# A change to a kernel

A Trainium2 kernel in raw Bass. Each change is traced through the code before it is run; then its result is given, and at the end why.

## The inputs

From the reference program:

~~~python
kernel_name = 'mk_flamingo_gated_d2_seqx_r4_2f54d1'
~~~

The reference program's inputs, by name, type and shape:

~~~text
x: float32 [8, 256, 512]
ctx_2048: float32 [8, 256, 512]
mask_Bx1xSxS_fk0: float32 [8, 1, 256, 256]
g_xattn: float32 [2]
g_ffn: float32 [2]
L0_ffn_gate_w: float32 [64, 512]
L0_ffn_w_gate: float32 [64, 352, 512]
L0_ffn_w_up: float32 [64, 352, 512]
L0_ffn_w_down: float32 [64, 512, 352]
L0_ffn_sh_gate: float32 [704, 512]
L0_ffn_sh_up: float32 [704, 512]
L0_ffn_sh_down: float32 [512, 704]
L1_xattn_Wq: float32 [512, 512]
L1_xattn_Wk: float32 [512, 512]
L1_xattn_Wv: float32 [512, 512]
L1_xattn_Wo: float32 [512, 512]
L1_xattn_gate: float32 [1, 32, 1, 1]
L1_ffn_router_weight: float32 [8, 512]
L1_ffn_router_bias: float32 [8]
L1_ffn_gate_up_proj: float32 [8, 512, 1024]
L1_ffn_gate_up_proj_bias: float32 [8, 1024]
L1_ffn_down_proj: float32 [8, 512, 512]
L1_ffn_down_proj_bias: float32 [8, 512]
~~~

## The kernel

This version passes the check below. Parts that the changes do not touch are left out, as marked.

~~~python
import concourse.bass as bass
from concourse import mybir
from contextlib import ExitStack
F32 = mybir.dt.float32
U32 = mybir.dt.uint32
F32R = mybir.dt.float32r
ALU = mybir.AluOpType
ACT = mybir.ActivationFunctionType
AX = mybir.AxisListType
ds = bass.ds
P = 128
B, S, D = 8, 256, 512
T = B * S
TT = T // P
ST = S // P
# ... lines 16 to 19 left out
CT = CAP // P
# ... lines 21 to 27 left out
NTOK = 512
NH, HD = 32, 16
E1, I1, K1 = 8, 512, 2
JT = 3
JC = JT * P
# ... lines 33 to 38 left out
class Serial:
    def __init__(self, eng, sem, base, steps):
        self.eng, self.sem, self.base, self.steps, self.n = eng, sem, base, steps, 0
    def __call__(self, ins):
        self.n += 1
        ins.then_inc(self.sem, 1)
        self.eng.wait_ge(self.sem, self.base + self.n)
    def later(self, ins):
        self.n += 1
        ins.then_inc(self.sem, 1)
    def all(self):
        self.eng.wait_ge(self.sem, self.base + self.n)
    def close(self):
        assert self.n == self.steps, self.n
class Phase:
# ... lines 54 to 58 left out
    def ps(self, name, shape):
        return self.ctx.enter_context(self.nc.psum_tensor(self.prefix + name, shape, F32))
# ... lines 61 to 71 left out
def row(x, i):
    return x[:, ds(i, 1), :].rearrange("p o d -> p (o d)")
# ... lines 74 to 78 left out
ROW_STATS = 2 * TT
# ... lines 80 to 86 left out
        ph = Phase(nc, ctx, "i_")
# ... lines 88 to 108 left out
def layer0_attention(nc, t, d):
    scale = D ** -0.5
    with ExitStack() as ctx:
        ph = Phase(nc, ctx, "a_")
# ... lines 113 to 125 left out
        stats_ready, rstd_ready, q_ready, score_ready, bias_ready, prob_ready = ph.sems(
            "stats_ready rstd_ready q_ready score_ready bias_ready prob_ready")
        ctx_scaled, out_ready, x_added, batch_done, dve_step, pool_step, zero_ready = ph.sems(
# ... lines 129 to 146 left out
        def _(dve):
# ... lines 148 to 150 left out
            steps = 2 * DC
            with dve.Fori(0, B // 2) as j:
                for p in range(2):
# ... lines 154 to 168 left out
                    for s in range(ST):
                        dve.wait_ge(out_ready, ST * b + s + 1)
                        xs = row(t.x, ST * b + s)
# ... lines 172 to 190 left out
        def _(pe):
            pe.sem_inc(x_added, ST)
            with pe.Fori(0, B // 2) as j:
                for p in range(2):
# ... lines 195 to 197 left out
                    for e in range(DC):
                        for s in range(ST):
                            mm = pe.matmul(score[e][:, :], cn[p][:, s, e * P:(e + 1) * P], q[p][:, s, :], start=(s == 0), stop=(s == ST - 1))
                        mm.then_inc(score_ready, 1)
                    for s in range(ST):
                        pe.wait_ge(x_added, ST * b + s + 1)
                        for e in range(DC):
                            if s == 0:
                                pe.wait_ge(ctx_scaled, DC * b + e + 1)
                            mm = pe.matmul(out[s][:, :], cts[p][:, e, s * P:(s + 1) * P], prob[p][:, e, :], start=(e == 0), stop=(e == DC - 1))
                        mm.then_inc(out_ready, 1)
def transposed_tile(pe, psum, src, t):
    for c in range(DC):
        mm = pe.transpose(psum[:, c * P:(c + 1) * P], src[:, c * P:(c + 1) * P], t.ident[:, :])
# ... lines 212 to 230 left out
def route_and_share(nc, t, d):
    W = E0 + 2
    NF = len(FTS)
    NS = NTOK // P
    with ExitStack() as ctx:
        ph = Phase(nc, ctx, "r_")
# ... lines 237 to 269 left out
        exp_asked, exp_ready, chosen_ready, counted, placed, loads_ready, routed, dve_step, pool_step = ph.sems(
            "exp_asked exp_ready chosen_ready counted placed loads_ready routed dve_step pool_step")
        addr_ready, staged, tiles_staged, gate_done, up_done, silu_ready, h_ready, out_done, x_added = ph.sems(
# ... lines 273 to 311 left out
        def _(act):
            def copy_tile(i, p):
# ... lines 314 to 316 left out
                act.activation(xts[p][:, :], tp[p][:, :], ACT.Copy).then_inc(xts_ready, 1)
            def copy_logits(i, p):
                act.wait_ge(logit_ready, 2 + i + 1)
                act.activation(row(logit, i), lg[p][:, 0:E0], ACT.Copy).then_inc(logit_out, 1)
# ... lines 321 to 329 left out
            act.activation(logit[:, :, :], logit[:, :, :], ACT.Exp).then_inc(exp_ready, 1)
# ... lines 331 to 337 left out
        def _(dve):
            row_stats(dve, Serial(dve, dve_step, 0, ROW_STATS), t, stats6)
            dve.sem_inc(stats_ready, 1)
            dve.wait_ge(rstd_ready, 1)
            with dve.Fori(0, TT // 2) as j:
                for p in range(2):
# ... lines 344 to 346 left out
                    dve.tensor_scalar(xns[p][:, :], row(t.x, i), t.mv_at(i, 0), t.rstd_at(i), ALU.subtract, ALU.mult).then_inc(xn_ready, 1)
            dve.sem_inc(h_ready, 2)
            dve.sem_inc(x_added, 2)
            def hidden(n, k):
# ... lines 351 to 354 left out
                dve.tensor_tensor(h[0:m, k, :], sg[k % 2][0:m, :], pu[k % 2][0:m, :], ALU.mult).then_inc(h_ready, 1)
            def add(n, s):
                dve.wait_ge(out_done, n * NS + s + 1)
                xs = row(t.x, n * NS + s)
                dve.scalar_tensor_tensor(out=xs, in0=po[s % 2][:, :], scalar=t.gates[:, 1:2], in1=xs,
                                         op0=ALU.mult, op1=ALU.add).then_inc(x_added, 1)
# ... lines 361 to 366 left out
            dve.wait_ge(exp_ready, 1)
# ... lines 368 to 380 left out
            for i in range(1, TT + 1):
                ins = dve.tensor_tensor(chosen_before[:, i, :], chosen_before[:, i - 1, :], chosen[:, i - 1, :], ALU.add)
# ... lines 383 to 396 left out
            dve.sem_inc(placed, 1)
# ... lines 398 to 426 left out
        def _(pe):
            pe.sem_inc(tp_ready, 2)
            pe.sem_inc(logit_ready, 2)
# ... lines 430 to 434 left out
            def logits(i, p, first=False):
# ... lines 436 to 438 left out
                for c in range(DC):
                    mm = pe.matmul(lg[p][:, 0:E0], xts[p][:, c * P:(c + 1) * P], gate_wt[:, c, :], start=(c == 0), stop=(c == DC - 1))
                mm.then_inc(logit_ready, 1)
# ... lines 442 to 453 left out
            def up(n, k):
                f, m = FTS[k]
                pe.wait_ge(h_ready, n * NF + k + 1)
                for w, psum, done in ((wg, pg, gate_done), (wu, pu, up_done)):
                    for c in range(DC):
                        mm = pe.matmul(psum[k % 2][0:m, :], w[:, c, f:f + m], t.xt[:, c, ds(n * NTOK, NTOK)], start=(c == 0), stop=(c == DC - 1))
                    mm.then_inc(done, 1)
            def down(n):
                pe.wait_ge(h_ready, n * NF + NF + 2)
                for s in range(NS):
                    pe.wait_ge(x_added, n * NS + s + 1)
                    for k, (f, m) in enumerate(FTS):
                        mm = pe.matmul(po[s % 2][:, :], h[0:m, k, s * P:(s + 1) * P], wd[0:m, k, :], start=(k == 0), stop=(k == NF - 1))
                    mm.then_inc(out_done, 1)
# ... lines 468 to 473 left out
            for i in range(0, TT, TT // 2):
                pe.matmul(count[:, i:i + TT // 2, :], t.before[:, :], chosen[:, i:i + TT // 2, :], start=True, stop=False)
                mm = pe.matmul(count[:, i:i + TT // 2, :], t.ones[:, :], chosen_before[:, i:i + TT // 2, :], start=False, stop=True)
            mm.then_inc(counted, 1)
# ... lines 478 to 485 left out
def experts(nc, t, d):
    with ExitStack() as ctx:
        ph = Phase(nc, ctx, "e_")
        NF = len(FT0)
# ... lines 490 to 492 left out
        xs = [ph.sb(f"xs{p}", [P, CT, D]) for p in range(2)]
# ... lines 494 to 497 left out
        tp = [ph.ps(f"tp{p}", [P, D]) for p in range(2)]
        pg = [ph.ps(f"pg{p}", [P, D]) for p in range(2)]
        pu = [ph.ps(f"pu{p}", [P, D]) for p in range(2)]
        po = [ph.ps(f"po{p}", [P, D]) for p in range(2)]
# ... lines 502 to 516 left out
        def _(sp):
            with sp.Fori(0, E0 // 2) as j:
# ... lines 519 to 526 left out
        def _(pool):
            pool.sem_inc(tp_ready, 2 * CT)
            with pool.Fori(0, E0 // 2) as j:
                for p in range(2):
                    e = 2 * j + p
                    def body(n):
                        pool.wait_ge(tp_ready, CT * (e + 1))
                        pool.dma_start(xs[p][:, 0:n, :], d["slots"][ds(e * CAP, n * P), :].rearrange("(s p) d -> p s d", p=P)).then_inc(xs_in[p], 16)
                    by_load(pool, e, body)
        @block.scalar
        def _(act):
            def copy_rows(e, p):
                def body(n):
                    for s in range(n):
                        u = CT * e + s
                        act.wait_ge(tp_ready, 2 * CT + u + 1)
                        act.activation(xt[p][:, :, s * P:(s + 1) * P], tp[(CT * p + s) % 2][:, :].rearrange("p (c s) -> p c s", c=DC),
                                       ACT.Copy).then_inc(xt_ready, rest(n, s))
# ... lines 545 to 560 left out
            with act.Fori(0, E0 // 2 - 1) as j:
# ... lines 562 to 573 left out
        def _(dve):
            dve.sem_inc(h_ready, 2)
            dve.sem_inc(eo_ready, 2)
            def hidden_and_out(j, p, first=False):
                e = 2 * j + p
                def body(n):
                    for k, (f, m) in enumerate(FT0):
# ... lines 581 to 584 left out
                        dve.tensor_tensor(h[p][0:m, k, 0:n * P], sg[q][0:m, 0:n * P], pu[q][0:m, 0:n * P], ALU.mult).then_inc(h_ready, 1)
                    if not first:
# ... lines 587 to 591 left out
            for p in range(2):
                hidden_and_out(0, p, first=True)
            with dve.Fori(1, E0 // 2) as j:
# ... lines 595 to 597 left out
        def _(pe):
            pe.sem_inc(out_done, 2 * CT)
            pe.sem_inc(xt_ready, 2)
            def transposes(j, e, p):
                def body(n):
                    pe.wait_ge(xs_in[p], 16 * (j + 1))
                    for s in range(n):
                        pe.wait_ge(xt_ready, CT * e + s + 1)
                        transposed_tile(pe, tp[(CT * p + s) % 2], xs[p][:, s, :], t).then_inc(tp_ready, rest(n, s))
                by_load(pe, e, body)
            def up(j, e, p):
                def body(n):
                    pe.wait_ge(weights_in[p], 16 * (2 + NF) * (j + 1))
                    pe.wait_ge(xt_ready, 2 + CT * (e + 1))
                    for k, (f, m) in enumerate(FT0):
# ... lines 613 to 615 left out
                        for c in range(DC):
                            mm = pe.matmul(pg[q][0:m, 0:n * P], wg[p][:, c, f:f + m], xt[p][:, c, 0:n * P], start=(c == 0), stop=(c == DC - 1))
                        mm.then_inc(gate_done, 1)
                        for c in range(DC):
                            mm = pe.matmul(pu[q][0:m, 0:n * P], wu[p][:, c, f:f + m], xt[p][:, c, 0:n * P], start=(c == 0), stop=(c == DC - 1))
                        mm.then_inc(up_done, 1)
                by_load(pe, e, body)
            def down(e, p):
                def body(n):
                    pe.wait_ge(h_ready, 2 + NF * (e + 1))
                    for s in range(n):
                        pe.wait_ge(eo_ready, CT * e + s + 1)
                        for k, (f, m) in enumerate(FT0):
                            mm = pe.matmul(po[(CT * p + s) % 2][:, :], h[p][0:m, k, s * P:(s + 1) * P], wd[p][0:m, k, :], start=(k == 0), stop=(k == NF - 1))
                        mm.then_inc(out_done, rest(n, s))
                by_load(pe, e, body)
            transposes(0, 0, 0)
            with pe.Fori(0, E0 // 2 - 1) as j:
# ... lines 634 to 644 left out
def combine(nc, t, d, prefix, choices):
    with ExitStack() as ctx:
        ph = Phase(nc, ctx, prefix)
# ... lines 648 to 655 left out
        def _(pool):
            pool.tensor_scalar(low[:, :, :], t.addr[:, :, :], 1.0, None, ALU.max).then_inc(addr_ready, 1)
            pool.wait_ge(addr_ready, 1)
            pool.tensor_scalar(addr_f[:, :, :], low[:, :, :], -1.0, None, ALU.add).then_inc(addr_ready, 1)
            pool.wait_ge(addr_ready, 2)
            with pool.Fori(0, TT // 2) as j:
                for p in range(2):
                    i = 2 * j + p
                    pool.wait_ge(y_used, choices * (i + 1))
                    pool.tensor_copy(frm[p][:, :], row(addr_f, i)).then_inc(staged, 1)
                    pool.wait_ge(staged, i + 1)
                    pool.sem_inc(tiles_staged, 1)
# ... lines 668 to 672 left out
        def _(dve):
            dve.sem_inc(y_used, 2 * choices)
            with dve.Fori(0, TT // 2) as j:
                for p in range(2):
                    i = 2 * j + p
                    dve.wait_ge(gathered[p], 16 * choices * (j + 1))
                    for k in range(choices):
                        xs = row(t.x, i)
                        w = t.weight[:, ds(i, 1), k:k + 1].rearrange("p o k -> p (o k)")
                        dve.scalar_tensor_tensor(out=xs, in0=y[p][:, k, :], scalar=w, in1=xs, op0=ALU.mult, op1=ALU.add).then_inc(y_used, 1)
# ... lines 683 to 685 left out
        ph = Phase(nc, ctx, "m_")
# ... lines 687 to 693 left out
            layer0_attention(nc, t, d)
            route_and_share(nc, t, d)
        experts(nc, t, d)
        combine(nc, t, d, "c_", K0)
def layer1_attention(nc, t, d):
    NU = ST * NH // 2
    NM = NH // 8
# ... lines 701 to 706 stand in the diff
    with ExitStack() as ctx:
        ph = Phase(nc, ctx, "q_")
        stats6 = ph.sb("stats6", [P, TT, 6])
        wq = ph.sb("wq", [P, DC, D])
        wk = ph.sb("wk", [P, DC, D])
        wv = ph.sb("wv", [P, DC, D])
        wo = ph.sb("wo", [P, NG, D])
        rope = ph.sb("rope", [P, 2, S])
        rep = ph.sb("rep", [P, 2, 2, 4, P], F32R)
        head_gate = ph.sb("head_gate", [P, NH // 2, 4])
        mask = ph.sb("mask", [P, ST, S])
        cxt = ph.sb("cxt", [P, DC, S])
        qs = ph.sb("qs", [P, NH // 2, S], F32R)
        ks = ph.sb("ks", [P, NH // 2, 2 * S], F32R)
        vv = ph.sb("vv", [P, KT, NH, HD])
        masked = ph.sb("masked", [P, 2, 2, S])
# ... lines 723 to 725 left out
        total = [ph.sb(f"total{p}", [P, 4]) for p in range(2)]
        share = [ph.sb(f"share{p}", [P, 4]) for p in range(2)]
        norm = [ph.sb(f"norm{p}", [P, 4]) for p in range(2)]
        prob = [ph.sb(f"prob{p}", [P, 2, 2 * S]) for p in range(NP)]
        probt, probt_at = [], []
        for p in range(2):
            probt_at.append(nc.sbuf_base)
            probt.append(ph.sb(f"probt{p}", [P, 4, KT, S]))
        turned, straight = ([x[:, k, :, :] for x in probt] for k in range(2))
        part_bytes = NM * S * 4
        high, low = ([nc.alloc_sbuf_tensor_at(f"q_{name}{p}", [P, NM, S], F32R, offset=probt_at[p] + k * part_bytes) for p in range(2)]
                     for name, k in (("high", 2), ("low", 3)))
        ots = ph.sb("ots", [P, NG, S])
# ... lines 739 to 746 stand in the diff
            "q_done k_done ak_done v_done av_done q_turned k_turned q_split k_split ak_high ak_split v_ready")
        rep_in, rep_ready, stack_done, stacked_act, stacked_dve = ph.sems("rep_in rep_ready stack_done stacked_act stacked_dve")
        score_ready, mask_used, top_ready, exp_ready, norm_ready, prob_ready, tps_ready, probt0_ready, probt1_ready, value_done = ph.sems(
            "score_ready mask_used top_ready exp_ready norm_ready prob_ready tps_ready probt0_ready probt1_ready value_done")
        ot_copied, out_ready, x_added, dve_step, pool_step, norm_seen, dve_seen = ph.sems("ot_copied out_ready x_added dve_step pool_step norm_seen dve_seen")
        block = ctx.enter_context(nc.Block())
        def stack_tiles(c):
            kind, m, a = c // 8, c // 4 % 2 * 2, c % 4
            dst = (qs[:, :, :], ks[:, :, 0:S], ks[:, :, S:2 * S])[kind]
            return kind, m, a, dst[:, 4 * m + a:4 * m + a + 5:4, :]
        def unit(u):
            g, s, pr = u // 4, u // 2 % 2, u % 2
            return g, s, pr, 2 * g + pr
        def value_parts(i):
# ... lines 761 to 767 stand in the diff
                sp.dma_start(w[:, :, :], d[n].rearrange("(c p) n -> p c n", p=P)).then_inc(weights_in, 16)
            sp.dma_start(wo[:, :, :], d["wo"]).then_inc(weights_in, 16)
            sp.dma_start(rope[:, :, :], d["rope"]).then_inc(weights_in, 16)
            sp.dma_start(probt[0][:, 0:2, :, :].rearrange("p a k s -> p (a k s)"), d["rep"]).then_inc(rep_in, 16)
            sp.dma_start(head_gate[:, :, :], d["head_gate"]).then_inc(weights_in, 16)
            def load(b):
                sp.dma_start(cxt[:, :, :], d["ctx_t"][ds(b, 1), :, :].rearrange("o (c p) s -> p (o c) s", p=P)).then_inc(ctx_in, 16)
# ... lines 775 to 778 left out
            with sp.Fori(1, B) as b:
# ... lines 780 to 784 left out
        def _(pool):
            pool.wait_ge(stats_ready, 1)
            row_rstd(pool, Serial(pool, pool_step, 0, 2), t)
            pool.sem_inc(rstd_ready, 1)
            with pool.Fori(0, B) as b:
                for u in range(NU):
                    pool.wait_ge(norm_ready, b * NU + u + 1)
                    pool.sem_inc(norm_seen, 1)
                    for k in range(4):
                        half = prob[u % NP][:, k % 2, (k // 2) * S:(k // 2 + 1) * S]
                        pool.tensor_scalar(half, half, norm[u % 2][:, k:k + 1], 1.0, ALU.mult, ALU.mult).then_inc(prob_ready, 1)
        @block.scalar
        def _(act):
            act.wait_ge(weights_in, 6 * 16)
            act.activation(head_gate[:, :, 2:4], head_gate[:, :, 2:4], ACT.Tanh).then_inc(gates_ready, 1)
            def prologue(b):
                for s in range(ST):
# ... lines 802 to 808 stand in the diff
                def values(k):
                    act.activation(vv[:, k, :, :], score[1 - k // ST][:, k % ST, :].rearrange("p (h d) -> p h d", d=HD), ACT.Copy).then_inc(v_ready, 1)
                for c in range(0, 8, 2):
                    stack(c)
                act.wait_ge(ak_done, b + 1)
                act.wait_ge(stack_done, NR * b + 8)
                act.activation(high[0][:, :, :], score[0][:, :, :].rearrange("p a (m s) -> p (a m) s", s=S), ACT.Copy).then_inc(ak_high, 1)
                act.wait_ge(v_done, b + 1)
                for k in range(ST):
                    values(k)
                for c in range(8, 16, 2):
                    stack(c)
                act.wait_ge(av_done, b + 1)
                for k in range(ST, KT):
                    values(k)
                for c in range(16, NR, 2):
                    stack(c)
                for i in range(NU + LT + 2):
                    if i == NU + LT - 1:
                        if not last:
                            prologue(b + 1)
                    v = i - LT
                    if 0 <= v < NU:
                        act.wait_ge(tps_ready, b * NU + v + 1)
                        g, s, pr, pair = unit(v)
                        if g >= 2 and v % 4 == 0:
                            act.wait_ge(value_done, b * NG + g - 1)
                        act.activation(probt[g % 2][:, 2 * pr + 1, :, s * P:(s + 1) * P], tps[:, 1, :].rearrange("p (n q) -> p n q", q=P), ACT.Copy).then_inc(probt1_ready, 1)
                    if i < NU:
                        act.wait_ge(top_ready, b * NU + i + 1)
                        if i >= NP:
                            act.wait_ge(tps_ready, b * NU + i - NP + 1)
                        for k in range(4):
                            src = masked[:, i % 2, k, :] if k < 2 else score[i % 2][:, k - 2, S:2 * S]
                            act.activation(prob[i % NP][:, k % 2, (k // 2) * S:(k // 2 + 1) * S], src, ACT.Exp,
                                           bias=ntop[i % 2][:, k:k + 1], accum_out=total[i % 2][:, k:k + 1]).then_inc(exp_ready, 1)
# ... lines 845 to 852 stand in the diff
        def _(dve):
            row_stats(dve, Serial(dve, dve_step, 0, ROW_STATS), t, stats6)
            dve.sem_inc(stats_ready, 1)
            dve.wait_ge(gates_ready, 1)
            step = Serial(dve, dve_step, ROW_STATS, 1)
            step(dve.memset(head_gate[:, :, 0:2], 1.0))
            dve.wait_ge(rep_in, 16)
            dve.tensor_copy(rep[:, :, :, :, :].rearrange("p a b c q -> p (a b c q)"), probt[0][:, 0:2, :, :].rearrange("p a k s -> p (a k s)")).then_inc(rep_ready, 1)
            dve.wait_ge(rep_ready, 1)
            dve.wait_ge(rstd_ready, 1)
            steps = 2 * 4 + 4 * NU
            def normalise(b):
                for s in range(ST):
                    dve.tensor_scalar(xns[:, s, :], row(t.x, ST * b + s), t.mv_at(ST * b + s, 0), t.rstd_at(ST * b + s),
                                      ALU.subtract, ALU.mult).then_inc(xn_ready, 1)
            def rotary(b, step):
                for n, done, raw_read, split in ((0, q_done, q_turned, q_split), (1, k_done, k_turned, k_split)):
                    dve.wait_ge(done, b + 1)
                    raw = score[n][:, :, :].rearrange("p a (m s) -> p (a m) s", s=S)
                    cos = rope[:, 0, :].unsqueeze(1).to_broadcast([P, NM, S])
                    sin = rope[:, 1, :].unsqueeze(1).to_broadcast([P, NM, S])
                    dve.sem_inc(dve_seen, 1)
                    step(dve.stream_shuffle(turned[n].rearrange("p m s -> p (m s)"), score[n][:, :, :].rearrange("p a f -> p (a f)"), SWAP))
                    dve.tensor_tensor(straight[n], raw, cos, ALU.mult).then_inc(raw_read, 1)
                    step(dve.tensor_tensor(turned[n], turned[n], sin, ALU.mult))
                    step(dve.tensor_tensor(straight[n], straight[n], turned[n], ALU.add))
                    step(dve.tensor_copy(high[n][:, :, :], straight[n]))
                    dve.tensor_tensor(low[n][:, :, :], straight[n], high[n][:, :, :].bitcast(F32), ALU.subtract).then_inc(split, 1)
            normalise(0)
# ... lines 882 to 889 stand in the diff
                for c in range(1, 8, 2):
                    stack(c)
                dve.wait_ge(ak_high, b + 1)
                dve.tensor_tensor(low[0][:, :, :], score[0][:, :, :].rearrange("p a (m s) -> p (a m) s", s=S), high[0][:, :, :].bitcast(F32), ALU.subtract).then_inc(ak_split, 1)
                for c in range(9, NR, 2):
                    stack(c)
                dve.wait_ge(mask_in, 16 * (b + 1))
                step(dve.tensor_scalar(mask[:, :, :], mask[:, :, :], FMIN, None, ALU.max))
                for i in range(NU + LT):
                    if i < NU:
                        g, s, pr, pair = unit(i)
# ... lines 901 to 906 stand in the diff
                                                           scalar=FMIN, op0=ALU.add, op1=ALU.max, accum_out=top[:, k:k + 1])
                            if i == NU - 1 and k == 1:
                                ins.then_inc(mask_used, 1)
# ... lines 910 to 928 stand in the diff
                    v = i - LT
                    if 0 <= v < NU:
                        dve.wait_ge(tps_ready, b * NU + v + 1)
                        g, s, pr, pair = unit(v)
# ... lines 933 to 950 stand in the diff
            def heads_by_position(psum, w, x):
                for m in range(NM):
                    for c in range(DC):
                        mm = pe.matmul(psum[:, m // 2, (m % 2) * S:(m % 2 + 1) * S], w[:, c, m * P:(m + 1) * P], x[:, c, :], start=(c == 0), stop=(c == DC - 1))
                return mm
            def positions_by_head(psum, w, x):
                for s in range(ST):
                    for c in range(DC):
                        mm = pe.matmul(psum[:, s, :], x[:, c, s * P:(s + 1) * P], w[:, c, :], start=(c == 0), stop=(c == DC - 1))
                return mm
            def turn(b):
                for s in range(ST):
                    pe.wait_ge(xn_ready, ST * b + s + 1)
                    transposed_tile(pe, score[1][:, s, :], xns[:, s, :], t).then_inc(xtp_ready, 1)
# ... lines 965 to 975 stand in the diff
                            pe.wait_ge((stacked_act, stacked_dve)[c % 2], NR // 2 * b + c // 2 - 1)
                        _, m, a, _ = stack_tiles(c)
                        n = kind % 2
                        pe.matmul(ring[c % 4], rep[:, min(kind, 1), 0, a, :], high[n][:, m:m + 2, :].rearrange("p m s -> p (m s)"), start=True, stop=False)
                        pe.matmul(ring[c % 4], rep[:, min(kind, 1), 1, a, :], low[n][:, m:m + 2, :].rearrange("p m s -> p (m s)"), start=False, stop=True).then_inc(stack_done, 1)
                pe.wait_ge(q_turned, b + 1)
# ... lines 982 to 988 stand in the diff
                pe.wait_ge(k_split, b + 1)
                stack(1)
                pe.wait_ge(ak_split, b + 1)
                positions_by_head(score[0], wv, cxt).then_inc(av_done, 1)
                stack(2)
                pe.wait_ge(stacked_act, NR // 2 * (b + 1))
                pe.wait_ge(stacked_dve, NR // 2 * (b + 1))
                pe.wait_ge(v_ready, KT * (b + 1))
                for i in range(NU + LT + 1):
                    if i < NU:
                        g, s, pr, pair = unit(i)
                        if i >= 2:
                            pe.wait_ge(exp_ready, 4 * (b * NU + i - 1))
                        for k in range(2):
                            mm = pe.matmul(score[i % 2][:, k, :], qs[64 * k:64 * k + 64, pair, s * P:(s + 1) * P], ks[64 * k:64 * k + 64, pair, :], start=True, stop=True)
                        mm.then_inc(score_ready, 1)
                    if i == NU + LT - 1 and not last:
                        turn(b + 1)
                    v = i - LT
                    if 0 <= v < NU:
                        pe.wait_ge(prob_ready, 4 * (b * NU + v + 1))
                        if v >= 1:
                            pe.wait_ge(probt0_ready, b * NU + v)
                            pe.wait_ge(probt1_ready, b * NU + v)
# ... lines 1013 to 1026 stand in the diff
                        q_product(b + 1)
# ... lines 1028 to 1040 stand in the diff
        t.addr = ph.sb("addr", [P, TT, 8])
        t.weight = ph.sb("weight", [P, TT, K1])
        t.mix = ph.sb("mix", [P, TT, E1])
        t.job_expert = ph.sb("job_expert", [P, NJ], U32)
        t.jobs = ph.sb("jobs", [P, 4], U32)
        with ExitStack() as inner:
            ph = Phase(nc, inner, "u_")
# ... lines 1048 to 1051 left out
def route1(nc, t, d):
    W = E1 + 8 - K1
    with ExitStack() as ctx:
        ph = Phase(nc, ctx, "w_")
# ... lines 1056 to 1070 left out
        total = ph.sb("total", [P, TT])
# ... lines 1072 to 1078 left out
        tp = [ph.ps(f"tp{p}", [P, D]) for p in range(2)]
        lg = [ph.ps(f"lg{p}", [P, D]) for p in range(2)]
        counts = ph.ps("counts", [P, D])
# ... lines 1082 to 1085 left out
        exp_asked, exp_ready, mix_ready, chosen_ready, counted, dve_step, pool_step = ph.sems(
            "exp_asked exp_ready mix_ready chosen_ready counted dve_step pool_step")
# ... lines 1088 to 1098 left out
        def _(pool):
            pool.sem_inc(xn_copied, 2)
            pool.wait_ge(stats_ready, 1)
            row_rstd(pool, Serial(pool, pool_step, 0, 2), t)
            pool.sem_inc(rstd_ready, 1)
            with pool.Fori(0, TT // 2) as j:
                for p in range(2):
                    i = 2 * j + p
                    pool.wait_ge(xn_ready, i + 1)
                    pool.tensor_copy(row(t.xn, i), xns[p][:, :]).then_inc(xn_copied, 1)
        @block.scalar
        def _(act):
            def copy_tile(i, p):
                act.wait_ge(tp_ready, 2 + i + 1)
                act.wait_ge(logit_ready, i + 1)
                act.activation(xts[p][:, :], tp[p][:, :], ACT.Copy).then_inc(xts_ready, 1)
            def copy_logits(i, p):
                act.wait_ge(logit_ready, 2 + i + 1)
                act.activation(logit[:, ds(i, 1), 0:E1].rearrange("p o e -> p (o e)"), lg[p][:, 0:E1], ACT.Copy).then_inc(logit_out, 1)
            copy_tile(0, 0)
            with act.Fori(0, TT // 2 - 1) as j:
# ... lines 1120 to 1126 left out
            act.activation(expd[:, :, :], expd[:, :, :], ACT.Exp).then_inc(exp_ready, 1)
        @block.vector
        def _(dve):
            row_stats(dve, Serial(dve, dve_step, 0, ROW_STATS), t, stats6)
            dve.sem_inc(stats_ready, 1)
            dve.wait_ge(rstd_ready, 1)
            with dve.Fori(0, TT // 2) as j:
                for p in range(2):
# ... lines 1135 to 1137 left out
                    dve.tensor_scalar(xns[p][:, :], row(t.x, i), t.mv_at(i, 0), t.rstd_at(i), ALU.subtract, ALU.mult).then_inc(xn_ready, 1)
            dve.wait_ge(logit_out, TT)
            dve.wait_ge(weights_in, 5 * 16)
            step = Serial(dve, dve_step, ROW_STATS, 4 + 2 * TT + TT + 3 + 16 + TT + 3 * K1)
            step(dve.tensor_tensor(logit[:, :, 0:E1], logit[:, :, 0:E1], router_b[:, :].unsqueeze(1).to_broadcast([P, TT, E1]), ALU.add))
# ... lines 1143 to 1151 left out
            for i in range(1, TT + 1):
                ins = dve.tensor_tensor(chosen_before[:, i, :], chosen_before[:, i - 1, :], chosen[:, i - 1, :], ALU.add)
# ... lines 1154 to 1157 left out
            dve.wait_ge(exp_ready, 1)
            step(dve.tensor_tensor(expd[:, :, :], expd[:, :, :], chosen[:, :, :], ALU.mult))
            step(dve.reduce_sum(total[:, :], expd[:, :, :], axis=AX.X))
            step(dve.reciprocal(total[:, :], total[:, :]))
            dve.tensor_tensor(t.mix[:, :, :], expd[:, :, :], over(total[:, :]), ALU.mult).then_inc(mix_ready, 1)
# ... lines 1163 to 1166 left out
            step(dve.tensor_tensor(jobs_up_to[:, :, :], jobs_of[:, :].unsqueeze(1).to_broadcast([P, E1, E1]), up_to[:, :, :], ALU.mult))
            step(dve.reduce_sum(job_end[:, :], jobs_up_to[:, :, :], axis=AX.X))
            step(dve.tensor_tensor(slot_base[:, :], job_end[:, :], jobs_of[:, :], ALU.subtract))
            step(dve.tensor_scalar(slot_base[:, :], slot_base[:, :], float(JC), 1.0, ALU.mult, ALU.add))
# ... lines 1171 to 1176 left out
            step(dve.reduce_sum(total[:, 0:2], job_counts[:, :].rearrange("p (j two) -> p two j", two=2), axis=AX.X))
            step(dve.tensor_copy(t.jobs[:, 1:3], total[:, 0:2]))
            step(dve.tensor_tensor(place[:, :, :], count, slot_base[:, :].unsqueeze(1).to_broadcast([P, TT, E1]), ALU.add))
            step(dve.tensor_tensor(place[:, :, :], place[:, :, :], chosen[:, :, :], ALU.mult))
# ... lines 1181 to 1183 left out
            dve.tensor_scalar(expd[:, :, :], t.mix[:, :, :], t.gates[:, 3:4], None, ALU.mult).then_inc(mix_ready, 1)
            dve.wait_ge(mix_ready, 2)
            for k in range(K1):
                slot = over(t.addr[:, :, k])
                step(dve.tensor_tensor(taken[:, :, 0:E1], place[:, :, :], slot, ALU.is_equal))
                step(dve.tensor_tensor(taken[:, :, 0:E1], taken[:, :, 0:E1], expd[:, :, :], ALU.mult))
# ... lines 1190 to 1192 left out
        def _(pe):
            pe.sem_inc(tp_ready, 2)
            pe.sem_inc(logit_ready, 2)
            def turn(i, p, first=False):
                pe.wait_ge(xn_ready, i + 1)
                if not first:
                    pe.wait_ge(xts_ready, i - 1)
                transposed_tile(pe, tp[p], xns[p], t).then_inc(tp_ready, 1)
            def logits(i, p, first=False):
                pe.wait_ge(xts_ready, i + 1)
                if not first:
                    pe.wait_ge(logit_out, i - 1)
                for c in range(DC):
                    mm = pe.matmul(lg[p][:, 0:E1], xts[p][:, c * P:(c + 1) * P], router_t[:, c, :], start=(c == 0), stop=(c == DC - 1))
                mm.then_inc(logit_ready, 1)
            pe.wait_ge(weights_in, 5 * 16)
            turn(0, 0, first=True)
            for i in range(2):
                turn(i + 1, 1 - i, first=(i == 0))
                logits(i, i, first=True)
            with pe.Fori(1, TT // 2 - 1) as j:
# ... lines 1214 to 1223 left out
def experts1(nc, t, d):
    NF = I1 // P
    with ExitStack() as ctx:
        ph = Phase(nc, ctx, "x_")
# ... lines 1228 to 1234 left out
        xs = [ph.sb(f"xs{p}", [P, JT, D]) for p in range(2)]
# ... lines 1236 to 1242 left out
        tp = [ph.ps(f"tp{p}", [P, D]) for p in range(2)]
# ... lines 1244 to 1250 left out
        addr_ready, scattered, down_b_in, mt_ready, mixt_ready, bias_ready, x_added, all_stored, bias_in, tp_ready, xt_ready, gate_done, up_done = ph.sems(
# ... lines 1252 to 1262 left out
        def _(sp):
# ... lines 1264 to 1271 left out
            for p in range(2):
                sp.dma_start(xs[p][:, :, :], slots_of(p)).then_inc(xs_in[p], 16)
            n = job_count(sp)
            with sp.Fori(1, NJ // 2) as j:
                for p in range(2):
                    job = 2 * j + p
                    with sp.If(n > job):
                        e = expert_of(sp, job)
                        sp.wait_ge(tp_ready, JT * (job - 1))
                        sp.dma_start(xs[p][:, :, :], slots_of(job)).then_inc(xs_in[p], 16)
# ... lines 1282 to 1284 left out
        def _(pool):
            pool.tensor_scalar(addr_f[:, :, :], t.addr[:, :, :], -1.0, None, ALU.add).then_inc(addr_ready, 1)
# ... lines 1287 to 1289 left out
            pool.sem_inc(addr_ready, 1)
# ... lines 1291 to 1295 left out
        def _(act):
            n = job_count(act)
            for k in range(DC):
                act.wait_ge(mt_ready, k + 1)
                act.activation(mixt[:, k * D:(k + 1) * D], mt[k][0:E1, :], ACT.Copy).then_inc(mixt_ready, 1)
            def copy_rows(job, p):
                for s in range(JT):
                    act.wait_ge(tp_ready, JT * job + s + 1)
                    act.activation(xt[p][:, :, s * P:(s + 1) * P], tp[(JT * p + s) % 2][:, :].rearrange("p (c s) -> p c s", c=DC),
                                   ACT.Copy).then_inc(xt_ready, 1)
            act.sem_inc(glu_ready, 2)
# ... lines 1307 to 1322 left out
            for p in range(2):
                act.wait_ge(stored[p], 16 * mine[p])
                act.sem_inc(all_stored, 1)
        @block.vector
        def _(dve):
            dve.sem_inc(eo_ready, 2)
            dve.sem_inc(up0_ready, 2)
            n = job_count(dve)
            with dve.Fori(0, TT // 2) as j:
                for p in range(2):
                    i = 2 * j + p
                    dve.wait_ge(bias_ready, i + 1)
                    dve.scalar_tensor_tensor(out=row(t.x, i), in0=po[p][:, :], scalar=t.gates[:, 3:4], in1=row(t.x, i),
                                             op0=ALU.mult, op1=ALU.add).then_inc(x_added, 1)
            dve.wait_ge(bias_in, 16)
            def one_job(job, j, p):
                e = expert_of(dve, job)
                def clamp_gate(k):
                    dve.wait_ge(gate_done, NF * job + k + 1)
                    dve.tensor_scalar(gate[k % 2][:, :], pg[k % 2][:, 0:JC], bgu[:, ds(e, 1), k:k + 1].rearrange("p o k -> p (o k)"),
                                      LIMIT, ALU.add, ALU.min).then_inc(gate_ready, 1)
                def clamp_up(k):
                    u = NF * job + k
                    dve.wait_ge(up_done, u + 1)
                    dve.tensor_scalar(up0[k % 2][:, :], pu[k % 2][:, 0:JC], bgu[:, ds(e, 1), NF + k:NF + k + 1].rearrange("p o k -> p (o k)"),
                                      LIMIT, ALU.add, ALU.min).then_inc(up0_ready, 1)
                    dve.wait_ge(up0_ready, 2 + u + 1)
                    dve.tensor_scalar(up1[k % 2][:, :], up0[k % 2][:, :], -LIMIT, 1.0, ALU.max, ALU.add).then_inc(up1_ready, 1)
                def glu(k):
                    u = NF * job + k
                    dve.wait_ge(sig_ready, u + 1)
                    dve.tensor_tensor(gate[k % 2][:, :], gate[k % 2][:, :], sig[k % 2][:, :], ALU.mult).then_inc(glu_ready, 1)
                    dve.wait_ge(glu_ready, 2 + u + 1)
                    dve.wait_ge(up1_ready, u + 1)
                    dve.tensor_tensor(h[p][:, k, :], gate[k % 2][:, :], up1[k % 2][:, :], ALU.mult).then_inc(h_ready, 1)
# ... lines 1358 to 1376 left out
        def _(pe):
            pe.sem_inc(xt_ready, 2)
            n = job_count(pe)
            def transposes(j, job, p):
                pe.wait_ge(xs_in[p], 16 * (j + 1))
                for s in range(JT):
                    pe.wait_ge(xt_ready, JT * job + s + 1)
                    transposed_tile(pe, tp[(JT * p + s) % 2], xs[p][:, s, :], t).then_inc(tp_ready, 1)
            def up(j, job, p):
                pe.wait_ge(weights_in[p], 32 * (j + 1))
                pe.wait_ge(xt_ready, 2 + JT * (job + 1))
                for k in range(NF):
                    pe.wait_ge(up0_ready, NF * job + k + 1)
                    for half, psum, done in ((0, pg, gate_done), (1, pu, up_done)):
                        for c in range(DC):
                            mm = pe.matmul(psum[k % 2][:, 0:JC], wgu[p][:, c, half, k * P:(k + 1) * P], xt[p][:, c, :], start=(c == 0), stop=(c == DC - 1))
                        mm.then_inc(done, 1)
            def down(job, p):
                pe.wait_ge(h_ready, NF * (job + 1))
                for s in range(JT):
                    pe.wait_ge(eo_ready, JT * job + s + 1)
                    for k in range(NF):
                        mm = pe.matmul(po[(JT * p + s) % 2][:, :], h[p][:, k, s * P:(s + 1) * P], wd[p][:, k, :], start=(k == 0), stop=(k == NF - 1))
                    mm.then_inc(out_done, 1)
            for k in range(DC):
                for i in range(DC * k, DC * (k + 1)):
                    mm = pe.transpose(mt[k][0:E1, (i % DC) * P:(i % DC + 1) * P], t.mix[:, i, :], t.ident[:, :])
                mm.then_inc(mt_ready, 1)
            pe.wait_ge(down_b_in, 16)
            for i in range(TT):
                if i % DC == 0:
                    pe.wait_ge(mixt_ready, i // DC + 1)
                if i >= 2:
                    pe.wait_ge(x_added, i - 1)
                pe.matmul(po[i % 2][:, :], mixt[:, i * P:(i + 1) * P], down_b[:, :], start=True, stop=True).then_inc(bias_ready, 1)
            pe.wait_ge(x_added, TT)
# ... lines 1413 to 1422 left out
def combine_and_store(nc, t, d):
    with ExitStack() as ctx:
        ph = Phase(nc, ctx, "y_")
# ... lines 1426 to 1444 left out
        def _(dve):
            for i in range(TT):
                dve.wait_ge(gathered[i], 16 * K1)
                for k in range(K1):
                    if k:
                        dve.wait_ge(y_added, (K1 - 1) * i + k)
                    ins = dve.scalar_tensor_tensor(out=t.x[:, i, :], in0=y[:, i, k, :], scalar=t.weight[:, i, k:k + 1], in1=t.x[:, i, :],
# ... lines 1452 to 1463 left out
        ph = Phase(nc, ctx, "g_")
# ... lines 1465 to 1470 left out
        t.gates = ph.sb("gates", [P, 4])
        t.ident = ph.sb("ident", [P, P])
        t.before = ph.sb("before", [P, P])
# ... lines 1474 to 1480 left out
def kernel(**inputs):
# ... lines 1482 to 1488 left out
    wo = np.zeros((128, NH // 4, D), np.float32)
# ... lines 1490 to 1504 left out
    head_gate = np.zeros((128, NH // 2, 4), np.float32)
# ... lines 1506 to 1540 left out
~~~

## The check

Each version is built for the chip and then run in the instruction-level simulator with its race detector on. The run must end, and the outputs must be finite and agree with the reference within bounds. A version can fail by a data race, a semaphore race, a deadlock, NaN or inf, wrong values, a read of memory that it has not written, or a refusal by the build. The simulator fills memory that was never written with NaN and refuses most reads of bytes that still belong to an earlier tile.

## Change 1, to the kernel above

~~~diff
--- before.py
+++ after.py
@@ -701,6 +701,7 @@
     NG = NH // 4
     NP = 4
     LT = 3
+    OS = NG // 2
     NR = 3 * NM * 4 // 2
     KT = 2 * ST
     SWAP = [i ^ (HD // 2) for i in range(32)]
@@ -739,8 +740,9 @@
         xt = prob[0][:, :, :].rearrange("p a (c s) -> p (a c) s", s=S)
         score = [ph.ps(f"score{p}", [P, 2, D]) for p in range(2)]
         tps = ph.ps("tps", [P, 2, D])
-        ot = [ph.ps(f"ot{p}", [P, D]) for p in range(2)]
-        ring = [tps[:, 0, :], tps[:, 1, :], ot[0][:, :], ot[1][:, :]]
+        ot = ph.ps("ot", [P, D])
+        out = ph.ps("out", [P, D])
+        ring = [tps[:, 0, :], tps[:, 1, :], ot[:, :], out[:, :]]
         weights_in, ctx_in, mask_in, gates_ready, stats_ready, rstd_ready, xn_ready, xtp_ready, xt_ready = ph.sems(
             "weights_in ctx_in mask_in gates_ready stats_ready rstd_ready xn_ready xtp_ready xt_ready")
         q_done, k_done, ak_done, v_done, av_done, q_turned, k_turned, q_split, k_split, ak_high, ak_split, v_ready = ph.sems(
@@ -761,7 +763,7 @@
             v = i - LT - 4
             if v == NU - 4:
                 return [(NG - 1, n) for n in range(KT)]
-            return [(v // 4, v % 4)] if 0 <= v < NU - 4 else []
+            return [(v // 4, n) for n in ((0,), (1,), (2, 3), ())[v % 4]] if 0 <= v < NU - 4 else []
         @block.sync
         def _(sp):
             for w, n in ((wq, "wq"), (wk, "wk"), (wv, "wv")):
@@ -802,7 +804,7 @@
                     act.wait_ge(xtp_ready, ST * b + s + 1)
                     act.activation(xt[:, :, s * P:(s + 1) * P], score[1][:, s, :].rearrange("p (c s) -> p c s", c=DC), ACT.Copy).then_inc(xt_ready, 1)
             prologue(0)
-            def batch(b, last=False):
+            def batch(b, first=False, last=False):
                 def stack(c):
                     act.wait_ge(stack_done, NR * b + c + 1)
                     act.activation(stack_tiles(c)[3], ring[c % 4].rearrange("p (t s) -> p t s", s=S), ACT.Copy).then_inc(stacked_act, 1)
@@ -845,8 +847,9 @@
                     for g, n in value_parts(i - 1):
                         if n == KT - 1:
                             act.wait_ge(value_done, b * NG + g + 1)
-                            act.activation(ots[:, g, :], ot[g % 2][:, 0:S], ACT.Copy).then_inc(ot_copied, 1)
-            with act.Fori(0, B - 1) as b:
+                            act.activation(ots[:, g, :], ot[:, 0:S], ACT.Copy).then_inc(ot_copied, 1)
+            batch(0, first=True)
+            with act.Fori(1, B - 1) as b:
                 batch(b)
             batch(B - 1, last=True)
         @block.vector
@@ -882,8 +885,12 @@
             step = Serial(dve, dve_step, ROW_STATS + 1, 8)
             rotary(0, step)
             step.close()
-            def batch(b, last=False):
-                step = Serial(dve, dve_step, ROW_STATS + 1 + 8 + b * steps, steps)
+            def add_output(b, s):
+                dve.wait_ge(out_ready, ST * b + s + 1)
+                xs = row(t.x, ST * b + s)
+                dve.scalar_tensor_tensor(out=xs, in0=out[:, :], scalar=t.gates[:, 2:3], in1=xs, op0=ALU.mult, op1=ALU.add).then_inc(x_added, 1)
+            def batch(b, first=False, last=False):
+                step = Serial(dve, dve_step, ROW_STATS + 1 + 8 + b * steps, steps - 8 if last else steps)
                 def stack(c):
                     dve.wait_ge(stack_done, NR * b + c + 1)
                     dve.tensor_copy(stack_tiles(c)[3], ring[c % 4].rearrange("p (t s) -> p t s", s=S)).then_inc(stacked_dve, 1)
@@ -901,6 +908,8 @@
                         dve.wait_ge(score_ready, b * NU + i + 1)
                         if i >= 2:
                             dve.wait_ge(exp_ready, 4 * (b * NU + i - 1))
+                        if i:
+                            dve.wait_ge(top_ready, b * NU + i)
                         dve.sem_inc(dve_seen, 1)
                         for k in range(2):
                             ins = dve.tensor_tensor_reduce(out=masked[:, i % 2, k, :], in0=score[i % 2][:, k, 0:S], in1=mask[:, s, :], scale=1.0,
@@ -910,19 +919,21 @@
                             else:
                                 step.later(ins)
                         step.later(dve.reduce_max(top[:, 2:4], score[i % 2][:, :, S:2 * S], axis=AX.X))
-                        step.all()
+                    v = i - 1
+                    if 0 <= v < NU:
+                        if v >= 2:
+                            dve.wait_ge(prob_ready, 4 * (b * NU + v - 1))
+                        dve.wait_ge(exp_ready, 4 * (b * NU + v + 1))
+                        step.later(dve.reciprocal(share[v % 2][:, :], total[v % 2][:, :]))
+                    step.all()
+                    if i < NU:
                         if i == NU - 1:
                             dve.wait_ge(mask_used, b + 1)
                         dve.tensor_scalar(ntop[i % 2][:, :], top[:, :], -1.0, None, ALU.mult).then_inc(top_ready, 1)
-                        dve.wait_ge(top_ready, b * NU + i + 1)
-                    v = i - 1
                     if 0 <= v < NU:
-                        g, s, pr, pair = unit(v)
-                        if v >= 2:
-                            dve.wait_ge(prob_ready, 4 * (b * NU + v - 1))
-                        dve.wait_ge(exp_ready, 4 * (b * NU + v + 1))
-                        step(dve.reciprocal(share[v % 2][:, :], total[v % 2][:, :]))
-                        dve.tensor_tensor(norm[v % 2][:, :], share[v % 2][:, :], head_gate[:, pair, :], ALU.mult).then_inc(norm_ready, 1)
+                        dve.tensor_tensor(norm[v % 2][:, :], share[v % 2][:, :], head_gate[:, unit(v)[3], :], ALU.mult).then_inc(norm_ready, 1)
+                    if i == NU - 1:
+                        dve.wait_ge(top_ready, (b + 1) * NU)
                     if v == NU - 1:
                         if not last:
                             normalise(b + 1)
@@ -933,18 +944,17 @@
                         if g >= 2 and v % 4 == 0:
                             dve.wait_ge(value_done, b * NG + g - 1)
                         dve.tensor_copy(probt[g % 2][:, 2 * pr, :, s * P:(s + 1) * P], tps[:, 0, :].rearrange("p (n q) -> p n q", q=P)).then_inc(probt0_ready, 1)
+                    if i in (OS, 2 * OS) and not first:
+                        add_output(b - 1, i // OS - 1)
                 if not last:
                     rotary(b + 1, step)
-                for s in range(ST):
-                    dve.wait_ge(out_ready, ST * b + s + 1)
-                    xs = row(t.x, ST * b + s)
-                    dve.scalar_tensor_tensor(out=xs, in0=tps[:, s, :], scalar=t.gates[:, 2:3], in1=xs, op0=ALU.mult, op1=ALU.add).then_inc(x_added, 1)
-                if last:
-                    step.steps = 4 * NU
                 step.close()
-            with dve.Fori(0, B - 1) as b:
+            batch(0, first=True)
+            with dve.Fori(1, B - 1) as b:
                 batch(b)
             batch(B - 1, last=True)
+            for s in range(ST):
+                add_output(B - 1, s)
         @block.tensor
         def _(pe):
             pe.wait_ge(weights_in, 6 * 16)
@@ -965,11 +975,18 @@
             def q_product(b):
                 pe.wait_ge(xt_ready, ST * b + ST)
                 heads_by_position(score[0], wq, xt).then_inc(q_done, 1)
-            pe.sem_inc(x_added, ST)
             turn(0)
             q_product(0)
             heads_by_position(score[1], wk, xt).then_inc(k_done, 1)
-            def batch(b, last=False):
+            def output_part(b, n):
+                s, g0 = n // OS, 2 * (n % OS)
+                if n == OS:
+                    pe.wait_ge(x_added, ST * b + 1)
+                for g in (g0, g0 + 1):
+                    mm = pe.matmul(out[:, :], ots[:, g, s * P:(s + 1) * P], wo[:, g, :], start=(g == 0), stop=(g == NG - 1))
+                if g == NG - 1:
+                    mm.then_inc(out_ready, 1)
+            def batch(b, first=False, last=False):
                 def stack(kind):
                     for c in range(8 * kind, 8 * kind + 8):
                         if c >= 4:
@@ -982,7 +999,6 @@
                 pe.wait_ge(ctx_in, 16 * (b + 1))
                 heads_by_position(score[0], wk, cxt).then_inc(ak_done, 1)
                 pe.wait_ge(q_split, b + 1)
-                pe.wait_ge(x_added, ST * (b + 1))
                 stack(0)
                 pe.wait_ge(k_turned, b + 1)
                 positions_by_head(score[1], wv, xt).then_inc(v_done, 1)
@@ -1013,14 +1029,18 @@
                         for k in range(2):
                             mm = transposed_tile(pe, tps[:, k, :], prob[v % NP][:, k, :], t)
                         mm.then_inc(tps_ready, 1)
+                    if i < 2 * OS and not first:
+                        output_part(b - 1, i)
+                    if i == 2 * OS + 1 and not first:
+                        pe.wait_ge(x_added, ST * b)
                     for g, n in value_parts(i):
                         if n == 0:
                             pe.wait_ge(probt0_ready, b * NU + 4 * g + 4)
                             pe.wait_ge(probt1_ready, b * NU + 4 * g + 4)
-                            if g >= 2:
-                                pe.wait_ge(ot_copied, b * NG + g - 1)
+                            if g:
+                                pe.wait_ge(ot_copied, b * NG + g)
                         for c in range(4):
-                            mm = pe.matmul(ot[g % 2][32 * c:32 * c + HD, 0:S], vv[:, n, 4 * g + c, :], probt[g % 2][:, c, n, :], start=(n == 0), stop=(n == KT - 1))
+                            mm = pe.matmul(ot[32 * c:32 * c + HD, 0:S], vv[:, n, 4 * g + c, :], probt[g % 2][:, c, n, :], start=(n == 0), stop=(n == KT - 1))
                         if n == KT - 1:
                             mm.then_inc(value_done, 1)
                     if i == NU + LT - 1 and not last:
@@ -1028,13 +1048,12 @@
                 if not last:
                     heads_by_position(score[1], wk, xt).then_inc(k_done, 1)
                 pe.wait_ge(ot_copied, NG * (b + 1))
-                for s in range(ST):
-                    for g in range(NG):
-                        mm = pe.matmul(tps[:, s, :], ots[:, g, s * P:(s + 1) * P], wo[:, g, :], start=(g == 0), stop=(g == NG - 1))
-                    mm.then_inc(out_ready, 1)
-            with pe.Fori(0, B - 1) as b:
+            batch(0, first=True)
+            with pe.Fori(1, B - 1) as b:
                 batch(b)
             batch(B - 1, last=True)
+            for n in range(2 * OS):
+                output_part(B - 1, n)
 def moe1(nc, t, d):
     with ExitStack() as ctx:
         ph = Phase(nc, ctx, "v_")
~~~

### Trace

1. Hunks in the diff's order.
 - `OS = NG // 2` is new.
 - `ot` shrinks from two PSUM tensors to one, and `out` is new. `ring[2]` is `ot` and `ring[3]` is `out`.
 - `value_parts` now gives parts (0), (1), (2,3), () per group.
 - ACT: `first` argument; `ots` is copied from the single `ot`; batch 0 is peeled.
 - DVE: `add_output` reads `out`; the step total changes on the last batch; the `top_ready` wait moves; reciprocal joins the `step.all()` group; `add_output` runs at i = OS and 2*OS.
 - PE: initial `sem_inc(x_added, ST)` and the `x_added` wait before `stack(0)` go; `output_part` is interleaved; `ot_copied` thresholds change; a tail runs the last batch's output.

2. Constants: NG = 8, NU = 32, NM = 4, ST = 2, NR = 24, KT = 4, LT = 3, OS = 4, B = 8. PSUM: `score` takes 2 x 2 banks, `tps` 2, `ot` 1, `out` 1, so 8 banks as before. `out` is [P, 512] fp32, exactly one bank, and each output matmul writes 512 columns. The space fits.

3. Does `value_parts` cover every part once? v = i - 7. Group 0: i = 7 gives n = 0, i = 8 gives n = 1, i = 9 gives n = 2 and 3, i = 10 gives nothing. Group 6 runs at i = 31..33. v = 28 (i = 35) gives group 7, all four. PE runs i to 35 and ACT to 36, using `value_parts(i - 1)`. Eight `value_done` increments per batch, as the thresholds assume. Group g's units reach `probt` by i = 4g+6, and its parts begin at 4g+7.

4. Is the single `ot` safe? ACT copies group g at i = 4g+10 (group 7 at i = 36) after `value_done >= b * NG + g + 1`. PE starts group g+1 at i = 4g+11 with `ot_copied >= b * NG + g + 1`. ACT at 4g+10 needs only `tps_ready` from PE at 4g+10 and `top_ready` from DVE at 4g+10, so no cycle arises. Group 6 is copied at ACT i = 34, after the prologue; that prologue needs PE's `turn`, which stands in PE i = 34 before its wait at i = 35. Group 0 has no `ot_copied` wait, but PE's `stacked_act >= 12(b+1)` drains `ring[2]`, and the previous batch ended on `ot_copied >= NG * (b + 1)`. The copy reads all 128 partitions; the stack matmuls wrote them all through `ring[2]`.

5. `stack(0)` lost its `x_added` wait, and c = 0..3 have no ring wait. Who still reads the four banks? `tps`: PE's group 7 waited for `probt0_ready` and `probt1_ready` at b*32+32, so both readers have finished. `ot`: drained as above. `out`: in batch b-1 PE passed `x_added >= ST * (b - 1)` at i = 9, which covers the adds of batch b-2. Batch 1 follows a batch with no adds, whose stack readers were waited for by `stacked_dve >= 12`. All four are free.

6. `output_part(b-1, i)` runs at i = 0..7. n = 0..3 gives s = 0 with g pairs 0-1 to 6-7, and n = 4..7 gives s = 1. `start` is only at g = 0, and `out_ready` rises at n = 3 and 7. Between parts PE writes `score`, `tps` and, from i = 7, `ot`. Could another group's start clear `out`'s bits? The Trainium skill's PSUM page puts the cleared region at one bank in the written quadrants; no other target shares `out`'s bank. The accumulation survives.

7. Counts for b = 1: at n = 4 PE waits `x_added >= 1`; DVE's add at i = 4 waits `out_ready >= 1` and gives it. At i = 9 PE waits `x_added >= 2`, given by DVE at i = 8. The removed initial increment agrees with the new thresholds. For b = 7: n = 4 waits 13, i = 9 waits 14; the tail waits 15.

8. Can that interleaving deadlock? PE i = 4 emits scores and `tps_ready` for v = 1 before `output_part`. DVE i = 4 needs score 4, exp of unit 3, and `tps_ready` 2, all earlier than PE's wait. DVE i = 8 needs `tps_ready` 6, from PE i = 8, before PE's i = 9 wait. No cycle.

9. `ots` is read by batch b-1's output during batch b. Is it overwritten early? ACT's first copy waits for `value_done` of group 0, issued at PE i = 9 after all output matmuls. The skill's TensorE page says MATMULs complete in program order, so the reads are over. Before the first read, PE waited for all eight `ot_copied` at the previous batch's end.

10. DVE reordering. `top` is rewritten at i only after `top_ready >= b * NU + i`, the completion of ntop(i-1); the last is waited at i = 31. ntop(i) follows `step.all()` over the reductions, and at i = 31 also `mask_used`. The reciprocal is in the same `step.all()`, so `norm` reads a finished `share`. Serial counting: per batch one mask step, 4*32 - 1 loop steps, 8 rotary steps = 136; the last batch 128 = `steps - 8`. Closed.

11. Buffers around the merged group: `share` and `norm` at v reuse v-2's slots after `prob_ready >= 4 * (b*NU + v - 1)`, which follows `norm_ready` of v-2. `total[i % 2]` is rewritten by ACT only after `top_ready` i+1, later than reciprocal i-2's `step.all()`. Does the ntop wait on exp i-1 form a loop? ACT's exp i-1 needs ntop i-1 and `tps_ready` for unit i-4, from PE i-1, whose inputs come from DVE i-2. At i = 32 only reciprocal 31 and its norm remain, and `step.all()` at i = 33 and 34 is already met.

12. Rotary aliases `probt`. Its q half waits for `q_done`, after group 6 (PE i = 33); its k half follows `k_done`, issued after i = 35. `probt` slot reuse at v = 4g needs group g-2, finished at i = 4g+1, before 4g+3. Batch 0 uses integer indices, as the final batch already does; loops 1..6 plus peeled 0 and 7 make eight.

13. Nothing found stays open. The riskiest access is PE's unguarded first stack write to `out` through `ring[3]`; `if i == 2 * OS + 1 and not first: pe.wait_ge(x_added, ST * b)` closes it. The forecast is a pass.

Verdict before the run: it passes the check (chance of passing: 90 in 100).

### Result

The version passed the check.

## Why change 1 passed

A near version failed with a data race:

~~~text
PsumBankConflict: PSUM bank conflict (core 0): Activation READ(q_ot) and the earlier PE WRITE(q_ot) both use PSUM bank 6, partitions 0-31, and nothing orders them: the earlier instruction is PE instruction #3221 and engine Activation is only synchronized with PE instructions through #3220.
Prior Instruction I-7359 :  PE Matmult wait:S[q_probt1_ready]>=8 out=[dt.float32@q_ot_set+256:[[512, 16], [1, 256]]] in=[dt.float32@q_probt1_set:[[4096, 128], [1, 256]], dt.float32@q_vv_set+64:[[2048, 128], [1, 16]]] start_tensor_calc=True stop_tensor_calc=False tile_size=(128, 32) tile_position=(0, 0) 
[cut]
~~~

From that version to this one:

~~~diff
--- before.py
+++ after.py
@@ -741,7 +741,7 @@
         score = [ph.ps(f"score{p}", [P, 2, D]) for p in range(2)]
         tps = ph.ps("tps", [P, 2, D])
-        ot = ph.ps("ot", [P, 2, S])
+        ot = ph.ps("ot", [P, D])
         out = ph.ps("out", [P, D])
-        ring = [tps[:, 0, :], tps[:, 1, :], ot[:, :, :].rearrange("p a s -> p (a s)"), out[:, :]]
+        ring = [tps[:, 0, :], tps[:, 1, :], ot[:, :], out[:, :]]
         weights_in, ctx_in, mask_in, gates_ready, stats_ready, rstd_ready, xn_ready, xtp_ready, xt_ready = ph.sems(
             "weights_in ctx_in mask_in gates_ready stats_ready rstd_ready xn_ready xtp_ready xt_ready")
@@ -764,5 +764,5 @@
             if v == NU - 4:
                 return [(NG - 1, n) for n in range(KT)]
-            return [(v // 4, v % 4)] if 0 <= v < NU - 4 else []
+            return [(v // 4, n) for n in ((0,), (1,), (2, 3), ())[v % 4]] if 0 <= v < NU - 4 else []
         @block.sync
         def _(sp):
@@ -848,5 +848,5 @@
                         if n == KT - 1:
                             act.wait_ge(value_done, b * NG + g + 1)
-                            act.activation(ots[:, g, :], ot[:, g % 2, :], ACT.Copy).then_inc(ot_copied, 1)
+                            act.activation(ots[:, g, :], ot[:, 0:S], ACT.Copy).then_inc(ot_copied, 1)
             batch(0, first=True)
             with act.Fori(1, B - 1) as b:
@@ -1038,8 +1038,8 @@
                             pe.wait_ge(probt0_ready, b * NU + 4 * g + 4)
                             pe.wait_ge(probt1_ready, b * NU + 4 * g + 4)
-                            if g >= 2:
-                                pe.wait_ge(ot_copied, b * NG + g - 1)
+                            if g:
+                                pe.wait_ge(ot_copied, b * NG + g)
                         for c in range(4):
-                            mm = pe.matmul(ot[32 * c:32 * c + HD, g % 2, :], vv[:, n, 4 * g + c, :], probt[g % 2][:, c, n, :], start=(n == 0), stop=(n == KT - 1))
+                            mm = pe.matmul(ot[32 * c:32 * c + HD, 0:S], vv[:, n, 4 * g + c, :], probt[g % 2][:, c, n, :], start=(n == 0), stop=(n == KT - 1))
                         if n == KT - 1:
                             mm.then_inc(value_done, 1)
~~~

The easiest place to break is the single PSUM tensor `ot`. ACT copies group g out of it while PE is about to start group g+1 in the same bank. The order comes from `if g: pe.wait_ge(ot_copied, b * NG + g)`, which holds group g's first matmul until g copies of the batch, those of groups 0 to g-1, are complete. Group 0 is covered by the earlier `pe.wait_ge(ot_copied, NG * (b + 1))` of the previous batch and the `stacked_act` wait.

The near version kept two 256-column halves, `ot[:, g % 2, :]`, in one bank and waited only `if g >= 2` for `b * NG + g - 1`. Its message shows a PE write to `q_ot_set+256` after `q_probt1_ready>=8`, which is 4*1+4: group 1, part 0, of batch 0. No wait on `ot_copied` stood before it. The Activation read is likely group 0's copy, since the message does not print its columns. Different columns did not help. The message rejects the pair by bank and partitions, and the Trainium skill's PSUM page states the same rule for the chip: two engines in one bank and quadrant collide even on disjoint columns.

The trace in hindsight. The forecast was right. Step 4 decided it: it places group g's copy at ACT i = 4g+10 and group g+1's start at PE i = 4g+11 behind `ot_copied`. Step 1 is false in "the step total changes on the last batch": it was `4 * NU` = 128 and is now `steps - 8` = 136 - 8 = 128. Step 6 is false in that PE writes `ot` between parts: at i = 7 `output_part` stands before the `value_parts` loop, so the first `ot` write follows the last part. The other counts hold on recount, among them 136 per batch, waits of 13, 14 and 15 on `x_added`, and eight banks. Step 13 names the stack write to `out` as riskiest, while the near run broke at `ot`; step 4 had already closed that one. The pass settles, for the simulator only, the doubts about `out` in step 5, the interleaved accumulation in step 6 and deadlock in steps 8 and 11. No step rested on left-out lines.

To carry over. When two accumulation buffers are merged into one PSUM bank, check that the wait before the next group's first matmul covers the copy of the immediately preceding group, even where the two groups use disjoint columns.
